# Preparation block: placement and issue time of the node-feature chunk loads, and the order of the rank-offset matmul

A Trainium2 kernel in raw Bass, reviewed for correctness before it was run.

## The reference

~~~python
import numpy as np
import jax
import jax.numpy as jnp
def _softmax(x, axis=-1):
    return jax.nn.softmax(x, axis=axis)
def _gelu(x):
    return jax.nn.gelu(x, approximate=True)
def _silu(x):
    return jax.nn.silu(x)
def _sigmoid(x):
    return jax.nn.sigmoid(x)
def _layernorm(x, axis=-1, eps=1e-05):
    m = jnp.mean(x, axis=axis, keepdims=True)
    v = jnp.var(x, axis=axis, keepdims=True)
    return (x - m) / jnp.sqrt(v + eps)
def _scatter_add(tgt, idx, src, axis=0):
    return tgt.at[idx].add(src)
def _segment_sum(src, seg, n):
    return jax.ops.segment_sum(src, seg, n)
kernel_name = 'mk_gnn_resnorm_d4_gnn_r8_725115'
def setup_inputs(seed: int=0):
    np.random.seed(seed)
    _w = jnp.asarray
    def _rec_inputs():
        import jax
        import jax.numpy as jnp
        _gk = jax.random.key(seed)
        x = -0.0003713 + 1 * jax.random.normal(jax.random.fold_in(_gk, 1), (12500, 128), jnp.float32)
        src = jax.random.randint(jax.random.fold_in(_gk, 2), (200000,), 0, 12500, jnp.int32)
        dst = jax.random.randint(jax.random.fold_in(_gk, 3), (200000,), 0, 12500, jnp.int32)
        _o = jnp.argsort(dst, stable=True)
        src = src[_o]
        dst = dst[_o]
        edge_weight = jax.random.uniform(jax.random.fold_in(_gk, 13), (200000,), jnp.float32, 0.0, 0.999998)
        return (x, src, dst, edge_weight)
    x, src, dst, edge_weight = _rec_inputs()
    def _L0_gnn_setup():
        import jax, jax.numpy as jnp
        import numpy as np
        N_NODES = 12500
        N_INCID = 250000
        HIDDEN = 128
        N_HE = 12500
        key = jax.random.key(seed)
        k1, k2, k3 = jax.random.split(key, 3)
        node_feats = jax.random.normal(k1, (N_NODES, HIDDEN), dtype=jnp.float32)
        hyperedge_index = jax.random.randint(k2, (2, N_INCID), 0, N_HE, dtype=jnp.int64)
        bound = float(np.sqrt(6.0 / (HIDDEN + 1)))
        W = jax.random.uniform(k3, (1, HIDDEN), dtype=jnp.float32, minval=-bound, maxval=bound)
        return {'node_feats': node_feats, 'hyperedge_index': hyperedge_index, 'num_hyperedges': N_HE, 'W': W}
    _L0_gnn_all = _L0_gnn_setup()
    _L0_gnn_in = {k: v for k, v in _L0_gnn_all.items() if k in ('W',)}
    del _L0_gnn_all
    def _L1_gnn_setup():
        import jax, jax.numpy as jnp
        import numpy as np
        LEAKY_SLOPE = 0.2
        N_NODES = 6250
        N_EDGES = 100000
        IN_DIM = 128
        OUT_DIM = 64
        HEADS = 4
        MLP_HID = 256
        MLP_OUT = 128
        def _gat_forward(node_embeddings, src, dst, W_n, a_src, a_dst, mlp_W1, mlp_b1, mlp_W2, mlp_b2):
            N = node_embeddings.shape[0]
            h = jnp.einsum('nc,hcd->nhd', node_embeddings, W_n)
            s_src = jnp.einsum('nhd,hd->nh', h, a_src)
            s_dst = jnp.einsum('nhd,hd->nh', h, a_dst)
            e = jax.nn.leaky_relu(s_src[src] + s_dst[dst], negative_slope=LEAKY_SLOPE)
            e_max = jax.ops.segment_max(e, dst, num_segments=N)
            ex = jnp.exp(e - e_max[dst])
            den = jax.ops.segment_sum(ex, dst, num_segments=N)
            m = h[src]
            num = jax.ops.segment_sum(ex[:, :, None] * m, dst, num_segments=N)
            safe_den = jnp.where(den > 0, den, 1.0)
            head_out = jax.nn.relu(num / safe_den[:, :, None])
            concat = head_out.reshape(N, -1)
            hidden = jax.nn.relu(concat @ mlp_W1 + mlp_b1)
            return hidden @ mlp_W2 + mlp_b2
        key = jax.random.key(seed)
        ks = jax.random.split(key, 10)
        node_embeddings = jax.random.normal(ks[0], (N_NODES, IN_DIM), dtype=jnp.float32)
        src = jax.random.randint(ks[1], (N_EDGES,), 0, N_NODES, dtype=jnp.int32)
        dst = jax.random.randint(ks[2], (N_EDGES,), 0, N_NODES, dtype=jnp.int32)
        W_n = jax.random.normal(ks[3], (HEADS, IN_DIM, OUT_DIM), dtype=jnp.float32) * (1.0 / np.sqrt(IN_DIM))
        a_src = jax.random.normal(ks[4], (HEADS, OUT_DIM), dtype=jnp.float32) * (1.0 / np.sqrt(OUT_DIM))
        a_dst = jax.random.normal(ks[5], (HEADS, OUT_DIM), dtype=jnp.float32) * (1.0 / np.sqrt(OUT_DIM))
        mlp_W1 = jax.random.normal(ks[6], (HEADS * OUT_DIM, MLP_HID), dtype=jnp.float32) * (1.0 / np.sqrt(HEADS * OUT_DIM))
        mlp_b1 = jnp.zeros((MLP_HID,), dtype=jnp.float32)
        mlp_W2 = jax.random.normal(ks[7], (MLP_HID, MLP_OUT), dtype=jnp.float32) * (1.0 / np.sqrt(MLP_HID))
        mlp_b2 = jnp.zeros((MLP_OUT,), dtype=jnp.float32)
        return {'node_embeddings': node_embeddings, 'src': src, 'dst': dst, 'W_n': W_n, 'a_src': a_src, 'a_dst': a_dst, 'mlp_W1': mlp_W1, 'mlp_b1': mlp_b1, 'mlp_W2': mlp_W2, 'mlp_b2': mlp_b2}
    _L1_gnn_all = _L1_gnn_setup()
    _L1_gnn_in = {k: v for k, v in _L1_gnn_all.items() if k in ('W_n', 'a_src', 'a_dst', 'mlp_W1', 'mlp_b1', 'mlp_W2', 'mlp_b2')}
    del _L1_gnn_all
    def _L2_gnn_setup():
        import jax, jax.numpy as jnp
        import numpy as np
        N_NODES = 6250
        N_EDGES = 100000
        IN_FEAT = 128
        OUT_FEAT = 128
        key = jax.random.key(seed)
        k1, k2, k3 = jax.random.split(key, 3)
        x = jax.random.normal(k1, (N_NODES, IN_FEAT), dtype=jnp.float32)
        edge_index = jax.random.randint(k2, (2, N_EDGES), 0, N_NODES, dtype=jnp.int32)
        limit = np.sqrt(6.0 / (IN_FEAT + OUT_FEAT)).astype(np.float32)
        W = jax.random.uniform(k3, (IN_FEAT, OUT_FEAT), minval=-limit, maxval=limit, dtype=jnp.float32)
        b = jnp.zeros((OUT_FEAT,), dtype=jnp.float32)
        return {'x': x, 'edge_index': edge_index, 'W': W, 'b': b}
    _L2_gnn_all = _L2_gnn_setup()
    _L2_gnn_in = {k: v for k, v in _L2_gnn_all.items() if k in ('W', 'b')}
    del _L2_gnn_all
    def _L3_gnn_setup():
        import jax, jax.numpy as jnp
        import numpy as np
        HID = 128
        N_NODES = 6250
        N_EDGES = 75000
        def _layernorm(x, gamma, beta, eps=1e-05):
            mu = jnp.mean(x, axis=-1, keepdims=True)
            var = jnp.var(x, axis=-1, keepdims=True)
            return (x - mu) * jax.lax.rsqrt(var + eps) * gamma + beta
        key = jax.random.key(seed)
        ks = jax.random.split(key, 12)
        d = HID
        s = lambda fan_in: 1.0 / np.sqrt(fan_in)
        return {'hidden': jax.random.normal(ks[0], (N_NODES, d), dtype=jnp.float32), 'edge_index': jax.random.randint(ks[1], (2, N_EDGES), 0, N_NODES, dtype=jnp.int32), 'edge_weight': jax.random.uniform(ks[2], (N_EDGES,), dtype=jnp.float32), 'We1': jax.random.uniform(ks[3], (2 * d + 1, d), jnp.float32, -s(2 * d + 1), s(2 * d + 1)), 'be1': jnp.zeros((d,), jnp.float32), 'We2': jax.random.uniform(ks[4], (d, d), jnp.float32, -s(d), s(d)), 'be2': jnp.zeros((d,), jnp.float32), 'Wu1': jax.random.uniform(ks[5], (2 * d, d), jnp.float32, -s(2 * d), s(2 * d)), 'bu1': jnp.zeros((d,), jnp.float32), 'Wu2': jax.random.uniform(ks[6], (d, d), jnp.float32, -s(d), s(d)), 'bu2': jnp.zeros((d,), jnp.float32), 'gamma': jnp.ones((d,), jnp.float32), 'beta': jnp.zeros((d,), jnp.float32)}
    _L3_gnn_all = _L3_gnn_setup()
    _L3_gnn_in = {k: v for k, v in _L3_gnn_all.items() if k in ('We1', 'be1', 'We2', 'be2', 'Wu1', 'bu1', 'Wu2', 'bu2', 'gamma', 'beta')}
    del _L3_gnn_all
    return {'x': x, 'src': src, 'dst': dst, 'edge_weight': edge_weight, 'L0_gnn_W': _L0_gnn_in['W'], 'L1_gnn_W_n': _L1_gnn_in['W_n'], 'L1_gnn_a_src': _L1_gnn_in['a_src'], 'L1_gnn_a_dst': _L1_gnn_in['a_dst'], 'L1_gnn_mlp_W1': _L1_gnn_in['mlp_W1'], 'L1_gnn_mlp_b1': _L1_gnn_in['mlp_b1'], 'L1_gnn_mlp_W2': _L1_gnn_in['mlp_W2'], 'L1_gnn_mlp_b2': _L1_gnn_in['mlp_b2'], 'L2_gnn_W': _L2_gnn_in['W'], 'L2_gnn_b': _L2_gnn_in['b'], 'L3_gnn_We1': _L3_gnn_in['We1'], 'L3_gnn_be1': _L3_gnn_in['be1'], 'L3_gnn_We2': _L3_gnn_in['We2'], 'L3_gnn_be2': _L3_gnn_in['be2'], 'L3_gnn_Wu1': _L3_gnn_in['Wu1'], 'L3_gnn_bu1': _L3_gnn_in['bu1'], 'L3_gnn_Wu2': _L3_gnn_in['Wu2'], 'L3_gnn_bu2': _L3_gnn_in['bu2'], 'L3_gnn_gamma': _L3_gnn_in['gamma'], 'L3_gnn_beta': _L3_gnn_in['beta']}
def reference(x, src, dst, edge_weight, L0_gnn_W, L1_gnn_W_n, L1_gnn_a_src, L1_gnn_a_dst, L1_gnn_mlp_W1, L1_gnn_mlp_b1, L1_gnn_mlp_W2, L1_gnn_mlp_b2, L2_gnn_W, L2_gnn_b, L3_gnn_We1, L3_gnn_be1, L3_gnn_We2, L3_gnn_be2, L3_gnn_Wu1, L3_gnn_bu1, L3_gnn_Wu2, L3_gnn_bu2, L3_gnn_gamma, L3_gnn_beta):
    import jax
    import jax.numpy as jnp
    def _L0_gnn_ref(node_feats, hyperedge_index, num_hyperedges, W):
        import jax, jax.numpy as jnp
        import numpy as np
        N_NODES = 12500
        N_INCID = 250000
        HIDDEN = 128
        N_HE = 12500
        node_idx = hyperedge_index[0]
        he_idx = hyperedge_index[1]
        gathered = node_feats[node_idx]
        scores = jnp.einsum('ed,d->e', gathered, W[0])
        seg_max = jax.ops.segment_max(scores, he_idx, num_segments=num_hyperedges)
        seg_max = jnp.where(jnp.isfinite(seg_max), seg_max, 0.0)
        w = jnp.exp(scores - seg_max[he_idx])
        denom = jax.ops.segment_sum(w, he_idx, num_segments=num_hyperedges)
        w_norm = w / jnp.maximum(denom, 1e-20)[he_idx]
        out = jax.ops.segment_sum(w_norm[:, None] * gathered, he_idx, num_segments=num_hyperedges)
        return out
    def _L1_gnn_ref(node_embeddings, src, dst, W_n, a_src, a_dst, mlp_W1, mlp_b1, mlp_W2, mlp_b2):
        import jax, jax.numpy as jnp
        import numpy as np
        LEAKY_SLOPE = 0.2
        N_NODES = 6250
        N_EDGES = 100000
        IN_DIM = 128
        OUT_DIM = 64
        HEADS = 4
        MLP_HID = 256
        MLP_OUT = 128
        def _gat_forward(node_embeddings, src, dst, W_n, a_src, a_dst, mlp_W1, mlp_b1, mlp_W2, mlp_b2):
            N = node_embeddings.shape[0]
            h = jnp.einsum('nc,hcd->nhd', node_embeddings, W_n)
            s_src = jnp.einsum('nhd,hd->nh', h, a_src)
            s_dst = jnp.einsum('nhd,hd->nh', h, a_dst)
            e = jax.nn.leaky_relu(s_src[src] + s_dst[dst], negative_slope=LEAKY_SLOPE)
            e_max = jax.ops.segment_max(e, dst, num_segments=N)
            ex = jnp.exp(e - e_max[dst])
            den = jax.ops.segment_sum(ex, dst, num_segments=N)
            m = h[src]
            num = jax.ops.segment_sum(ex[:, :, None] * m, dst, num_segments=N)
            safe_den = jnp.where(den > 0, den, 1.0)
            head_out = jax.nn.relu(num / safe_den[:, :, None])
            concat = head_out.reshape(N, -1)
            hidden = jax.nn.relu(concat @ mlp_W1 + mlp_b1)
            return hidden @ mlp_W2 + mlp_b2
        return _gat_forward(node_embeddings, src, dst, W_n, a_src, a_dst, mlp_W1, mlp_b1, mlp_W2, mlp_b2)
    def _L2_gnn_ref(x, edge_index, W, b):
        import jax, jax.numpy as jnp
        import numpy as np
        N_NODES = 6250
        N_EDGES = 100000
        IN_FEAT = 128
        OUT_FEAT = 128
        n = x.shape[0]
        loops = jnp.arange(n, dtype=edge_index.dtype)
        src = jnp.concatenate([edge_index[0], loops])
        dst = jnpp_concat = jnp.concatenate([edge_index[1], loops])
        deg = jax.ops.segment_sum(jnp.ones_like(dst, dtype=x.dtype), dst, num_segments=n)
        dinv = jnp.where(deg > 0, jax.lax.rsqrt(deg), 0.0)
        norm = dinv[src] * dinv[dst]
        h = x @ W
        msgs = h[src] * norm[:, None]
        out = jax.ops.segment_sum(msgs, dst, num_segments=n) + b
        return jax.nn.gelu(out, approximate=False)
    def _L3_gnn_ref(hidden, edge_index, edge_weight, We1, be1, We2, be2, Wu1, bu1, Wu2, bu2, gamma, beta):
        import jax, jax.numpy as jnp
        import numpy as np
        HID = 128
        N_NODES = 6250
        N_EDGES = 75000
        def _layernorm(x, gamma, beta, eps=1e-05):
            mu = jnp.mean(x, axis=-1, keepdims=True)
            var = jnp.var(x, axis=-1, keepdims=True)
            return (x - mu) * jax.lax.rsqrt(var + eps) * gamma + beta
        src, dst = (edge_index[0], edge_index[1])
        edge_inputs = jnp.concatenate([hidden[src], hidden[dst], edge_weight[:, None]], axis=1)
        h = jax.nn.gelu(edge_inputs @ We1 + be1, approximate=False)
        messages = h @ We2 + be2
        aggregated = jax.ops.segment_sum(messages, dst, num_segments=hidden.shape[0])
        u = jnp.concatenate([hidden, aggregated], axis=1)
        u = jax.nn.gelu(u @ Wu1 + bu1, approximate=False)
        updated = u @ Wu2 + bu2
        return _layernorm(hidden + updated, gamma, beta)
    edge_index = jnp.stack([src, dst])
    x = _layernorm(x + _L0_gnn_ref(x, edge_index, 12500, L0_gnn_W), axis=-1)
    x = _layernorm(x + _L1_gnn_ref(x, src, dst, L1_gnn_W_n, L1_gnn_a_src, L1_gnn_a_dst, L1_gnn_mlp_W1, L1_gnn_mlp_b1, L1_gnn_mlp_W2, L1_gnn_mlp_b2), axis=-1)
    x = _layernorm(x + _L2_gnn_ref(x, edge_index, L2_gnn_W, L2_gnn_b), axis=-1)
    x = _layernorm(x + _L3_gnn_ref(x, edge_index, edge_weight, L3_gnn_We1, L3_gnn_be1, L3_gnn_We2, L3_gnn_be2, L3_gnn_Wu1, L3_gnn_bu1, L3_gnn_Wu2, L3_gnn_bu2, L3_gnn_gamma, L3_gnn_beta), axis=-1)
    return x
_drawn_inputs = setup_inputs
def setup_inputs(seed=0):
    import zlib
    import numpy as np
    out = dict(_drawn_inputs(seed))
    spreads = {'L1_gnn_mlp_b1': (0.0, 0.1),
     'L1_gnn_mlp_b2': (0.0, 0.1),
     'L2_gnn_b': (0.0, 0.1),
     'L3_gnn_be1': (0.0, 0.1),
     'L3_gnn_be2': (0.0, 0.1),
     'L3_gnn_bu1': (0.0, 0.413),
     'L3_gnn_bu2': (0.0, 0.1),
     'L3_gnn_gamma': (1.0, 0.2),
     'L3_gnn_beta': (0.0, 0.1)}
    factors = {'edge_weight': 53.035}
    for name, (base, spread) in spreads.items():
        noise = np.random.default_rng([zlib.crc32(name.encode()), seed]).standard_normal(out[name].shape)
        drawn = base * np.exp(spread * noise) if base else spread * noise
        out[name] = jnp.asarray(drawn.astype(out[name].dtype))
    for name, factor in factors.items():
        out[name] = (out[name] * factor).astype(out[name].dtype)
    return out
~~~

## The kernel before

This version passed the check below.

Parts that the change does not touch are left out, as marked.

~~~python
from contextlib import ExitStack
import concourse.bass as bass
from concourse import mybir
F32 = mybir.dt.float32
BF16 = mybir.dt.bfloat16
I32 = mybir.dt.int32
U8 = mybir.dt.uint8
ALU = mybir.AluOpType
ACT = mybir.ActivationFunctionType
AX = mybir.AxisListType
P = 128
N = 12500
F = 128
E = 200000
H = 4
DH = 64
NT = -(-N // P)
NP = NT * P
NLAST = N - (NT - 1) * P
NB = 16
EB = NB * P
B = -(-E // EB)
ELAST = E - (B - 1) * EB
PAD_NODE = NP - 1
RANKS = N + 4 * P + 4
TILES = -(-E // P)
GR = -(-TILES // 4)
SIZE = [min(4, TILES - 4 * g) for g in range(GR)]
QB, BASE, REL = 64, 32, 0
DRANKS = NP + 2 * P
BIG = 1.0e30
SEED = 1597463007.0
RING = 8
APART = 6
FETCHED = ([NB * b + NB - 1 for b in range(3, 96, APART)], [NB * b + NB - 1 for b in range(6, 96, APART)])
DEEP = 3
W0, W1, XR = F + 1, H * DH + H + 1, F + 8
GX = 18
assert B <= P and ELAST % P == 64
# ... lines 40 to 43 left out
def prog(nc, a, out, stop=99, debug=False):
    kind = "ExternalOutput" if debug else "Internal"
    def dram(name, shape, dt):
        return nc.dram_tensor(name, shape, dt, kind=kind).ap()
    wcol_d = dram("wcol_d", (P, B * NB), F32)
    pen_d = dram("pen_d", (B * NB, P + 1), F32)
    rowpen_d = dram("rowpen_d", (2, B, NB), F32)
    lrrow_d = dram("lrrow_d", (B, EB), U8)
    base_d = dram("base_d", (B, NB), I32)
    rel_d = dram("rel_d", (B, NB), I32)
    qbase_d = dram("qbase_d", (B, NB // 4), I32)
    t0_d = dram("t0_d", (NP, W0), F32)
    t1_d = dram("t1_d", (NP, W1), F32)
    t2_d = dram("t2_d", (NP, F), F32)
# ... lines 58 to 63 left out
    with ExitStack() as top:
        def sb(name, shape, dt=F32, ctx=top):
            return ctx.enter_context(nc.sbuf_tensor(name, shape, dt))
# ... lines 67 to 75 left out
        s_far = [top.enter_context(nc.semaphore(f"s_far{i}")) for i in range(DEEP)]
# ... lines 77 to 84 left out
        s_g = [top.enter_context(nc.semaphore(f"s_ring{i}")) for i in range(RING)]
        s_in = [top.enter_context(nc.semaphore(f"s_in{i}")) for i in range(3)]
# ... lines 87 to 90 left out
        with ExitStack() as ctx:
            acc = sb("acc0", [P, 1, RANKS], F32, ctx)
            with nc.psum_tensor("hist", [NT, P], F32) as hist:
                with ExitStack() as ring:
                    rows = sb("rows0", [P, 32, 4, W0], F32, ring)
                    tables = dict(wcol=wcol_d, pen=pen_d, rowpen=rowpen_d, lrrow=lrrow_d, base=base_d, rel=rel_d, qbase=qbase_d,
                                  t0=t0_d, bd=bd_d, xp=xp_d)
                    prepare(nc, sb, acc, rows, wn, vs, consts, a, tables)
                    if stop <= 0:
                        return
                    for i, n in enumerate((16, 16, 16, 16, 8)):
                        consts["landed"][i] += 16 * n
                    edge_soft(nc, sb, 1, t0_d, acc, hist, dict(consts, rows=rows), d)
                    for i, n in enumerate((32, 32, 20, 20, 19)):
                        consts["landed"][i + 3] += 16 * n
                if debug:
                    dump(nc, acc[:, :, :].rearrange("p a r -> p (a r)"), dram("acc0_d", (P, RANKS), F32))
                if stop <= 1:
                    return
                node0(nc, sb, acc, wn, vs, consts, a, d)
        first.close()
        if stop <= 2:
            return
        big = sb("big", [P, 2, RANKS])
        edge_soft(nc, sb, H, t1_d, big, None, dict(consts, dn=dn, dinv=dinv, gout=gout), d)
        if debug:
            dump(nc, big[:, :, :].rearrange("p a r -> p (a r)"), dram("acc1_d", (P, 2 * RANKS), F32))
        if stop <= 3:
            return
        node1(nc, sb, big, dn, dinv, gout, consts, a, d)
        w = {n: sb(f"w_{n}", shape, dt) for n, shape, dt in (
            ("we", [P, 2, F], F32), ("be", [P, F], F32), ("bet", [P, F], F32), ("wu", [P, 2, F], F32), ("wu2", [P, F], F32),
            ("gam", [P, F], F32), ("V", [P, F], F32), ("wg", [P, F], F32), ("bg", [P, F], F32), ("bu1", [P, 1], F32), ("v9", [9, F], BF16), ("b3", [3, 4, F], BF16),
            ("one3", [3, P], BF16))}
        consts["flist"] = sb("flist", [33, max(map(len, FETCHED)) * P], I32)
        edge_light(nc, sb, "sum", t2_d, big, dict(consts, dn=dn, w=w, a=a), d)
        node2(nc, sb, big, dinv, w, consts, a, d)
        if stop <= 5:
            return
        edge_light(nc, sb, "mlp", t3_d, big, dict(consts, crow=a["L3_gnn_We1"][2 * F:2 * F + 1, :]), dict(d, dst=bd_d))
        node3(nc, sb, big, gout, w, consts, a, d, out)
def prepare(nc, sb, acc, rows, wn, vs, c, a, d):
    ident, iota, iotap, ones, idx, lr, regs, lrf, hi, lo, wb = (
        c[n] for n in ("ident", "iota", "iotap", "ones", "idx", "lr", "regs", "lrf", "hi", "lo", "wb"))
    full, QT = (B - 1) * EB, NB // 4
    CT, NC = 14, 7
    assert NT == CT * NC and 4 * GX + 4 * CT <= 4 * 32
    flat = rows[:, :, :, :].rearrange("p g t f -> p (g t) f")
    with ExitStack() as ctx:
        def s(name, shape, dt=F32):
            return sb(name, shape, dt, ctx)
        def sem(name):
            return ctx.enter_context(nc.semaphore(name))
        scratch = [acc[0:B, 0, k * EB:(k + 1) * EB] for k in range(6)]
        srci, srcf, dsti, dstf, wrow, hif = scratch
        hii, cum, start, rel = srci, srci, dsti, dstf
        srci, hii, dsti = srci.bitcast(I32), hii.bitcast(I32), dsti.bitcast(I32)
        xw = acc[:, 0, EB:2 * EB].rearrange("p (t f) -> p t f", f=F)
        lof = s("lof", [B, EB])
        ii, ip = s("ii", [P, P], I32), s("ip", [P, 1], I32)
        tri = s("tri", [P, P])
        prevl, nextf = s("prevl", [B, 1], I32), s("nextf", [B, 1], I32)
        pl = s("pl", [B, 2])
        pen = s("pen", [B, NB, P + 1])
        rowpen = s("rowpen", [B, 2, NB])
        bf, off = s("bf", [B, NB]), s("off", [B, 1])
        bi, ri, qi = s("bi", [B, NB], I32), s("ri", [B, NB], I32), s("qi", [B, QT], I32)
        lrb = s("lrb", [B, EB], U8)
        wcol = s("wcol", [P, B, NB])
        zero = s("zero", [P, 2 * XR])
        tail = s("tail", [P, 1, W0])
        wnT, a2 = s("wnT", [DH, H, F]), s("a2", [DH, 2, H])
        ti = [ctx.enter_context(nc.psum_tensor(f"ti{i}", [P, 4, P], F32)) for i in range(2)]
        tp = [ctx.enter_context(nc.psum_tensor(f"tp{i}", [P, 4, P], F32)) for i in range(2)]
        offp = ctx.enter_context(nc.psum_tensor("offp", [P, 1], F32))
        pv = ctx.enter_context(nc.psum_tensor("pv", [P, 2 * H], F32))
        side = ctx.enter_context(nc.psum_tensor("side", [P, 512], F32))
        wbp, zp, c0 = side[:, 0:F], side[0:B, F:F + 1], side[0:B, F + 1:F + 1 + NB]
        s_iota, s_made, s_idx, s_off, s_tp, s_ev = (sem(n) for n in ("s_iota", "s_made", "s_idx", "s_off", "s_tp", "s_ev"))
        s_src, s_dst, s_w = c["s_in"]
        s_st, s_rb, s_sc, s_wn = (sem(n) for n in ("s_st", "s_rb", "s_sc", "s_wn"))
        PAD, CONST, SRCF, HL, CUM, REST, BASES = range(1, 8)
        s_x, s_xo = [sem(f"s_x{i}") for i in range(4)], [sem(f"s_xo{i}") for i in range(2)]
        block = ctx.enter_context(nc.Block(no_gpsimd_drain=True))
        def main(t, x):
            return t[0:B - 2, :], x[0:(B - 2) * EB].rearrange("(b e) -> b e", e=EB)
        def last_rows(e, t, x, done):
            e.dma_start(t[B - 2:B - 1, :], x[(B - 2) * EB:full].rearrange("(b e) -> b e", b=1)).then_inc(done, 16)
            e.dma_start(t[B - 1:B, 0:ELAST], x[full:E].rearrange("(b e) -> b e", b=1)).then_inc(done, 16)
        def slot(c):
            n = CT if c < NC - 1 else CT - 1
            k = 4 * GX + CT * (c % 4)
            return flat[:, k:k + n, :], c * CT, n
        def load_x(e, c):
            x, t, n = slot(c)
            e.dma_start(x[:, :, 0:F], a["x"][t * P:(t + n) * P, :].rearrange("(t p) f -> p t f", p=P)).then_inc(s_x[c % 4], 16)
        @block.gpsimd
        def _(e):
            e.iota(ii[:, :], [[1, P]], base=0, channel_multiplier=0).then_inc(s_iota, 1)
            e.iota(ip[:, :], [[1, 1]], base=0, channel_multiplier=1).then_inc(s_iota, 1)
            for g in range(GX):
                b16, q = divmod(g, QT)
                e.wait_ge(s_idx, q + 1)
                for j in range(4):
                    t = 4 * q + j
                    e.indirect_dma_start(rows[:, g, j, 0:F], None, a["x"],
                                         bass.IndirectOffsetOnAxis(ap=idx[:, b16, t:t + 1].bitcast(I32), axis=0)
                                         ).then_inc(c["s_g"][g // 4], 16)
        @block.sync
        def _(e):
            e.dma_start(*main(srci, a["src"])).then_inc(s_src, 16)
            e.wait_ge(s_made, PAD)
            last_rows(e, srci, a["src"], s_src)
            e.dma_start(*main(dsti, a["dst"])).then_inc(s_dst, 16)
            last_rows(e, dsti, a["dst"], s_dst)
            x = a["dst"]
            e.dma_start(prevl[1:B - 1, :], x[0:full - EB].rearrange("(b e) -> b e", e=EB)[:, EB - 1:EB],
                        allow_slow_non_contiguous=True).then_inc(s_dst, 16)
            e.dma_start(prevl[B - 1:B, :], x[full - 1:full].rearrange("(b e) -> b e", b=1)).then_inc(s_dst, 16)
            e.dma_start(nextf[0:B - 2, :], x[EB:full].rearrange("(b e) -> b e", e=EB)[:, 0:1],
                        allow_slow_non_contiguous=True).then_inc(s_dst, 16)
            e.dma_start(nextf[B - 2:B - 1, :], x[full:full + 1].rearrange("(b e) -> b e", b=1)).then_inc(s_dst, 16)
            e.dma_start(*main(wrow, a["edge_weight"])).then_inc(s_w, 16)
            last_rows(e, wrow, a["edge_weight"], s_w)
            for table, w in ((d["bd"], F), (d["xp"], XR)):
                e.dma_start(table[NP:DRANKS, :].rearrange("(p k) f -> p (k f)", p=P), zero[:, 0:2 * w]).then_inc(s_st, 16)
            e.wait_ge(s_made, CUM)
            e.dma_start(d["pen"].rearrange("(b t) e -> b t e", t=NB), pen[:, :, :]).then_inc(s_st, 16)
            e.wait_ge(s_made, BASES)
            for k in range(2):
                e.dma_start(d["rowpen"][k], rowpen[:, k, :]).then_inc(s_st, 16)
            e.dma_start(d["lrrow"], lrb[:, :]).then_inc(s_st, 16)
            e.wait_ge(s_ev, QT)
            e.dma_start(d["wcol"], wcol[:, :, :].rearrange("p b t -> p (b t)")).then_inc(s_st, 16)
            for k in range(NC):
                x, t, n = slot(k)
                e.wait_ge(s_sc, k + 1)
                e.dma_start(d["t0"][t * P:(t + n) * P, :].rearrange("(t p) f -> p t f", p=P), x).then_inc(s_xo[k % 2], 16)
                if 0 <= k - 1 < NC - 4:
                    e.wait_ge(s_xo[(k - 1) % 2], 16 * ((k - 1) // 2 + 1))
                    load_x(e, k + 3)
            e.wait_ge(s_sc, NC + 1)
            e.dma_start(d["t0"][(NT - 1) * P:NP, :].rearrange("(t p) f -> p t f", p=P), tail[:, :, :]).then_inc(s_st, 16)
            for i in range(2):
                e.wait_ge(s_xo[i], 16 * len(range(i, NC, 2)))
            e.wait_ge(s_st, 16 * 8)
        @block.scalar
        def _(e):
            e.wait_ge(s_src, 48)
            e.dma_start(wb[:, :], a["L0_gnn_W"][0:1, :].broadcast_to([P, F])).then_inc(s_x[0], 16)
            for k in range(4):
                load_x(e, k)
            e.wait_ge(s_made, PAD)
            e.dma_start(tail[0:NLAST, 0, 0:F], a["x"][(NT - 1) * P:N, :]).then_inc(s_x[1], 16)
            e.dma_start(wnT[:, :, :], a["WnT"]).then_inc(s_wn, 16)
            e.dma_start(a2[:, :, :], a["aT"]).then_inc(s_wn, 16)
            e.dma_start(wn[:, :, :], a["L1_gnn_W_n"].rearrange("h c d -> c h d")).then_inc(s_rb, 16)
            for k in range(4 * QT):
                m, q = divmod(k, QT)
                e.wait_ge(s_tp, QT + k + 1)
                e.copy((wcol, hi, lo, lrf)[m][:, :, 4 * q:4 * q + 4], tp[k % 2][:, :, 0:B].rearrange("p t b -> p b t")).then_inc(s_ev, 1)
            e.wait_ge(s_made, BASES)
            for n, x in (("base", bi), ("rel", ri), ("qbase", qi)):
                e.dma_start(d[n], x[:, :]).then_inc(s_rb, 16)
            e.wait_ge(s_rb, 64)
            for row, n in ((REL, "rel"), (BASE, "base"), (QB, "qbase")):
                x = d[n].rearrange("(o b) t -> o (b t)", o=1)
                e.dma_start(regs[row:row + 1, 0:x.shape[1]], x).then_inc(s_rb, 16)
            e.wait_ge(s_rb, 112)
        @block.tensor
        def _(e):
            e.wait_ge(s_made, CONST)
            e.wait_ge(s_made, SRCF)
            for q in range(QT):
                if q >= 2:
                    e.wait_ge(s_idx, q - 1)
                for j in range(4):
                    t = 4 * q + j
                    last = e.transpose(ti[q % 2][:, j, 0:B], srcf[:, t * P:(t + 1) * P], ident[0:B, 0:B])
                last.then_inc(s_tp, 1)
            e.wait_ge(s_wn, 32)
            for h in range(H):
                for k in range(2):
                    last = e.matmul(pv[:, k * H + h:k * H + h + 1], wnT[:, h, :], a2[:, k, h:h + 1], start=True, stop=True)
            last.then_inc(s_off, 1)
            for k in range(4 * QT):
                m, q = divmod(k, QT)
                if k == 0:
                    e.wait_ge(s_w, 48)
                if k == QT:
                    e.wait_ge(s_made, HL)
                if k == 3 * QT:
                    e.wait_ge(s_made, CUM)
                    e.matmul(offp[0:B, :], tri[0:B, 0:B], cum[:, EB - 1:EB], start=True, stop=True).then_inc(s_off, 1)
                    e.wait_ge(s_made, REST)
                if k >= 2:
                    e.wait_ge(s_ev, k - 1)
                for j in range(4):
                    t = 4 * q + j
                    last = e.transpose(tp[k % 2][:, j, 0:B], (wrow, hif, lof, rel)[m][:, t * P:(t + 1) * P], ident[0:B, 0:B])
                last.then_inc(s_tp, 1)
        @block.vector
        def _(e):
            for t, pad in ((srci, 0), (dsti, PAD_NODE), (wrow, 0.0)):
                e.memset(t[B - 2:B, ELAST:EB], pad)
            e.memset(prevl[:, :], -1)
            e.memset(nextf[:, :], PAD_NODE)
            e.memset(zero[:, :], 0.0)
            e.memset(tail[:, :, :], 0.0)
            e.memset(zp, 0.0)
            e.drain().then_inc(s_made, 1)
            e.wait_ge(s_iota, 2)
            e.tensor_copy(iota[:, :], ii[:, :])
            e.tensor_copy(iotap[:, :], ip[:, :])
            e.memset(ones[:, :], 1.0)
            e.memset(c["eps"][:, :], 1e-5)
            e.drain()
            one_hot(e, ident[:, :], iota[:, :], iotap[:, 0:1])
            e.tensor_scalar(tri[:, :], iota[:, :], iotap[:, 0:1], None, ALU.is_gt)
            e.drain().then_inc(s_made, 1)
            e.wait_ge(s_src, 48)
            e.tensor_copy(srcf, srci)
            e.drain().then_inc(s_made, 1)
            for q in range(QT):
                e.wait_ge(s_tp, q + 1)
                e.tensor_copy(idx[:, :, :].bitcast(I32)[:, :, 4 * q:4 * q + 4], ti[q % 2][:, :, 0:B].rearrange("p t b -> p b t"))
                e.drain().then_inc(s_idx, 1)
            e.wait_ge(s_dst, 16 * 7)
            e.tensor_copy(dstf, dsti)
            e.tensor_scalar(hii, dsti, 7, None, ALU.arith_shift_right)
            e.tensor_copy(pl[:, 0:1], prevl[:, :])
            e.tensor_copy(pl[:, 1:2], nextf[:, :])
            e.drain()
            e.tensor_copy(hif, hii)
            e.tensor_tensor(start[:, 1:EB], dstf[:, 1:EB], dstf[:, 0:EB - 1], ALU.not_equal)
            e.tensor_tensor(start[:, 0:1], dstf[:, 0:1], pl[:, 0:1], ALU.not_equal)
            e.drain()
            e.scalar_tensor_tensor(lof[:, :], hif, -float(P), dstf, ALU.mult, ALU.add)
            e.drain().then_inc(s_made, 1)
            e.tensor_tensor_scan(cum, start, zp.broadcast_to([B, EB]), 0.0, ALU.add, ALU.max)
            st = start.rearrange("b (t e) -> b t e", e=P)
            e.tensor_scalar(pen[:, :, 0:P], st, -2.0 * BIG, BIG, ALU.mult, ALU.add)
            e.tensor_scalar(pen[:, 0:NB - 1, P:P + 1], st[:, 1:NB, 0:1], -2.0 * BIG, BIG, ALU.mult, ALU.add)
            e.tensor_tensor(pl[:, 0:1], pl[:, 1:2], dstf[:, EB - 1:EB], ALU.not_equal)
            e.drain()
            e.tensor_scalar(pen[:, NB - 1, P:P + 1], pl[:, 0:1], -2.0 * BIG, BIG, ALU.mult, ALU.add)
            ct = cum.rearrange("b (t e) -> b t e", e=P)
            e.tensor_copy(c0, ct[:, :, 0])
            e.drain().then_inc(s_made, 1)
            e.tensor_tensor(rel.rearrange("b (t e) -> b t e", e=P), ct, c0.unsqueeze(2).broadcast_to([B, NB, P]), ALU.subtract)
            e.drain().then_inc(s_made, 1)
            e.tensor_copy(lrb[:, :], rel)
            e.tensor_reduce(rowpen[:, 0, :], pen[:, :, 0:P], AX.X, ALU.min)
            e.tensor_reduce(rowpen[:, 1, :], pen[:, :, 1:P + 1], AX.X, ALU.min)
            e.wait_ge(s_off, 2)
            e.tensor_copy(off[:, :], offp[0:B, :])
            e.drain()
            e.tensor_scalar(bf[:, :], ct[:, :, 0], off[:, 0:1], -1.0, ALU.add, ALU.add)
            e.drain()
            e.tensor_copy(bi[:, :], bf[:, :])
            bq = bf[:, :].rearrange("b (q j) -> b q j", j=4)
            e.tensor_copy(qi[:, :], bq[:, :, 0])
            e.tensor_tensor(ri[:, :].rearrange("b (q j) -> b q j", j=4), bq,
                            bq[:, :, 0:1].broadcast_to([B, QT, 4]), ALU.subtract)
            e.drain().then_inc(s_made, 1)
            def score(x, n):
                e.tensor_tensor(xw[:, 0:n, :], x[:, :, 0:F], wbp.unsqueeze(1).broadcast_to([P, n, F]), ALU.mult)
                e.drain()
                e.tensor_reduce(x[:, :, F:F + 1], xw[:, 0:n, :], AX.X, ALU.add)
                return e.drain()
            e.wait_ge(s_x[0], 32)
            e.tensor_copy(wbp, wb[:, :])
            e.drain()
            for k in range(NC):
                x, t, n = slot(k)
                e.wait_ge(s_x[k % 4], 16 * (k // 4 + 1 + (k % 4 < 2)))
                score(x, n).then_inc(s_sc, 1)
            score(tail, 1).then_inc(s_sc, 1)
            e.wait_ge(s_off, 1)
            e.tensor_copy(vs[:, :], pv[:, :])
            e.wait_ge(s_ev, 4 * QT)
            for x in (lrf, hi):
                e.memset(x[64:P, B - 1, ELAST // P:ELAST // P + 1], 200.0)
                e.memset(x[:, B - 1, ELAST // P + 1:NB], 200.0)
            e.drain()
            e.tensor_copy(lr[:, :, :], lrf[:, :, :])
            for q in range(4):
                e.wait_ge(c["s_g"][q], 16 * 16)
                score(flat[:, 16 * q:16 * q + 16, :], 16)
    for i, n in enumerate((3, 7, 3)):
        c["come"][i] += 16 * n
def dump(nc, src, dst):
    with nc.semaphore("s_dump" + dst.tensor.name) as s, nc.Block() as block:
        @block.sync
        def _(e):
            e.dma_start(dst, src).then_inc(s, 16)
            e.wait_ge(s, 16)
def load_values(nc, engine, ap, most):
    _, v = nc.values_load_multi_w_load_instructions(ap, engines=(engine,), min_val=0, max_val=most,
                                                    skip_runtime_bounds_check_because="no rank is above N")
    return v
def edge_light(nc, sb, mode, table, acc, c, d):
    mlp = mode == "mlp"
    NR, NS, ND, NW = RING, 4, 4, 2
    PE, DVE, SP = mybir.EngineType.PE, mybir.EngineType.DVE, mybir.EngineType.SP
    NQ = NB // 4
    with ExitStack() as ctx:
        def s(name, shape, dt=F32):
            return sb(f"{name}_{mode}", shape, dt, ctx)
        def ps(name, shape):
            return ctx.enter_context(nc.psum_tensor(f"{name}_{mode}", shape, F32))
        def sem(name):
            return ctx.enter_context(nc.semaphore(f"{name}_{mode}"))
        rows = s("rows", [P, NR, 4, F])
        idx, lr, regs = c["idx"], c["lr"], c["regs"]
        lanes = ([], FETCHED[1]) if mlp else FETCHED
        lane = {t: (q, k) for q, tiles in enumerate(lanes) for k, t in enumerate(tiles)}
        S = s("S", [P, NS, 4, P])
        zb = s("zb", [P, 512], BF16)
        iop = ps("iop", [P, 2, P])
        pn = [ps(f"pn{i}", [P, 512]) for i in range(2)]
        if mlp:
            lrb = s("lrb", [P, NW, EB], U8)
            w = s("w", [P, B, NB])
            crowb = s("crowb", [P, F])
            dw = s("dw", [P, ND, 4, F])
            ST = s("ST", [P, 2, 4, P])
            pre = [ps(f"pre{i}", [P, 4, P]) for i in range(2)]
            s_base = sem("s_base")
            s_edge = [sem(f"s_edge{i}") for i in range(NW)]
            s_dw = [sem(f"s_dw{i}") for i in range(ND)]
            s_st, s_ex, s_pre, s_gelu = sem("s_st"), sem("s_ex"), sem("s_pre"), sem("s_gelu")
        else:
            we2, we2T = s("we2", [P, F]), s("we2T", [P, F])
            be2, be9, betc, buc = s("be2", [P, 1]), s("be9", [P, 9]), s("betc", [P, 1]), s("buc", [P, 1])
            bu2, be3 = s("bu2", [3, F]), s("be3", [3, F])
            v9, v9r, v9p = s("v9", [9, F]), s("v9r", [9, F]), s("v9p", [9, 3, F], BF16)
            mask, degf, deg = s("mask", [9, 6]), s("degf", [NT, P]), s("deg", [NT, 3, P], BF16)
            pw = ps("pw", [P, 4, P])
            s_w, s_dd, s_p, s_pv = sem("s_w"), sem("s_dd"), sem("s_p"), sem("s_pv")
            many = [len(tiles) for tiles in lanes]
            fcol, fidx = s("fcol", [P, sum(many)]), s("fidx", [sum(many), P], I32)
            px = ps("px", [P, P])
            s_fx = sem("s_fx")
        flist = c["flist"]
        frow = [s(f"frow{q}", [P, DEEP, F]) for q in range(2)]
        s_far, before = [c["s_in"], c["s_far"]], [list(c["come"]), list(c["far"])]
        s_g, landed = c["s_g"], list(c["landed"])
        s_init, s_S, s_mm, s_add = sem("s_init"), sem("s_S"), sem("s_mm"), sem("s_add")
        block = ctx.enter_context(nc.Block(no_gpsimd_drain=True))
# ... lines 441 to 459 left out
        def _(e):
# ... lines 461 to 492 left out
            for g in range(GR):
                b, q = divmod(g, NQ)
                if q == 0:
                    if b >= NW:
                        e.wait_ge(s_ex, (b - NW + 1) * NQ)
                    e.dma_start(lrb[:, b % NW, :], d["lrrow"][b:b + 1, :].broadcast_to([P, EB])).then_inc(s_edge[b % NW], 16)
                    r0 = load_values(nc, SP, regs[BASE:BASE + 1, b * NB:(b + 1) * NB], N)
                if g >= ND:
# ... lines 501 to 588 left out
        def _(e):
# ... lines 590 to 685 left out
            def add(g, r0):
                e.drain()
                e.wait_ge(s_mm, g + 1)
                w = acc[:, 1, bass.ds(r0, 4 * P)]
                e.tensor_tensor(w, w, pn[g % 2][:, :], ALU.add).then_inc(s_add, 1)
            lag = 2 if mlp else 1
# ... lines 692 to 716 left out
CHAIN = ("score", "scoreT", "scan1", "row1", "scanI", "col1", "scan2", "row2", "scanJ", "col2", "scan3", "exp",
         "sum1", "row3", "scanT", "col3", "sum2", "row4", "scanK", "col4", "norm", "wT", "wc")
def edge_soft(nc, sb, heads, table, acc, hist, c, d):
    gat = heads > 1
    GB, last_sizes = (8, [7]) if gat else (16, [8, 8, 8, 5, 5, 5])
    TB = 4 * GB
    sizes = [GB] * ((GR - sum(last_sizes)) // GB) + last_sizes
    NBAT = len(sizes)
# ... lines 725 to 728 left out
    wid = H * DH if gat else F
    width = W1 if gat else W0
    NR, NS, LB = 2 * GB, 2 if gat else 4, 8
    AHEAD = NR - 2
    STEPS, ROOT = 6, 28
    count = [TB if gat else min(4 * n, TILES - 4 * f) for f, n in zip(first, sizes)]
    fetched = [min(4 * n, TILES - 4 * f) for f, n in zip(first, sizes)]
    PE, DVE, SP = mybir.EngineType.PE, mybir.EngineType.DVE, mybir.EngineType.SP
    ident, ones, idx, lr, regs = c["ident"], c["ones"], c["idx"], c["lr"] if heads > 1 else c["lrf"], c["regs"]
    with ExitStack() as ctx:
        def s(name, shape, dt=F32):
            return sb(f"{name}_h{heads}", shape, dt, ctx)
        def ps(name, shape):
            return ctx.enter_context(nc.psum_tensor(f"{name}_h{heads}", shape, F32))
        def sem(name):
            return ctx.enter_context(nc.semaphore(f"{name}_h{heads}"))
        rows = s("rows", [P, NR, 4, width]) if gat else c["rows"]
        early = 0 if gat else GX
        S = s("S", [P, NS, 4, P])
        zb = s("zb", [P, 512], BF16)
# ... lines 749 to 775 left out
        if gat:
            lrb = s("lrb", [P, 2, LB * P], U8)
            dw = s("dw", [P, 2, TB, 3 * H // 2])
            ST = s("ST", [P, 2, 4, P], BF16)
# ... lines 780 to 784 left out
        else:
            ho, lo = s("ho", [P, 2, 4, NT], BF16), s("lo1", [P, 2, 4, P], BF16)
            xw = s("xw", [P, 4 * (GX - GB), F])
            s_zero = sem("s_zero")
            HEAD, NUMBER = 44, GR - sum(last_sizes)
            cnt, ne, cum, local, pos, away, node, ntri = (s(n, [NT, P]) for n in
                                                          ("cnt", "ne", "cum", "local", "pos", "away", "node", "ntri"))
            lrh, off = s("lrh", [NT, P], BF16), s("off", [NT, 2])
            nump = ps("np", [P, 512])
            s_ho, s_hm, s_num, s_off, s_lrn = (sem(n) for n in ("s_ho", "s_hm", "s_num", "s_off", "s_lrn"))
        s_gb = [sem(f"s_gb{i}") for i in range(2)]
        s_pen = [sem(f"s_pen{i}") for i in range(2)]
# ... lines 797 to 802 left out
        def landed(b):
            if NBAT - b < len(last_sizes):
                return signal(b), c["landed"][b - NBAT] + 16 * fetched[b]
            own = [fetched[k] if gat else max(0, fetched[k] - max(0, 4 * GX - 4 * first[k])) for k in range(b % 2, b + 1, 2)]
            return signal(b), 16 * sum(own)
        def own_tiles(g):
# ... lines 809 to 863 left out
        def _(e):
            def caps(b):
                R, L = count[b] * heads, lines[b]
# ... lines 867 to 871 left out
            def exps(b):
                R = count[b] * heads
# ... lines 874 to 877 left out
            def weights(b):
                R = count[b] * heads
# ... lines 880 to 892 left out
            for i in range(-STEPS, GR):
# ... lines 894 to 896 left out
                for b, step in stages(i):
                    if step == 0:
                        caps(b)
                    if step == 0 and b == 0 and not gat:
                        e.wait_ge(s_init, 1)
                        for k in range(0, RANKS, 512):
                            n = min(512, RANKS - k)
                            last = e.copy(acc[:, 0, k:k + n], zb[:, 0:n])
                        last.then_inc(s_zero, 1)
                    if step == 2:
# ... lines 907 to 912 left out
        def _(e):
# ... lines 914 to 986 left out
            def number():
                e.matmul(hist[:, :], zb[:, 0:NT], zb[:, 0:P], start=False, stop=True).then_inc(s_hm, 1)
                e.wait_ge(s_num, 1)
                last = cum[:, P - 1:P]
                e.matmul(nump[0:1, 0:NT], last, ntri[:, 0:NT], start=True, stop=True)
                e.matmul(nump[0:NT, P:P + 1], ntri[:, 0:NT], last, start=True, stop=True)
                e.matmul(nump[0:NT, P + 1:P + 2], ones[0:NT, 0:NT], last, start=True, stop=True).then_inc(s_off, 1)
                e.wait_ge(s_num, 3)
                for k, t in enumerate((cnt, pos, node)):
                    last = e.transpose(nump[:, P + 8 + k * NT:P + 8 + (k + 1) * NT], t[:, :], ident[0:NT, 0:NT])
                last.then_inc(s_off, 1)
            for i in range(-AHEAD if gat else -STEPS, GR):
                todo = stages(i)
# ... lines 1000 to 1022 left out
        def _(e):
# ... lines 1024 to 1026 left out
            if gat:
                e.memset(acc[:, :, :], 0.0)
            e.memset(whole.I[:, :], -BIG)
            e.memset(whole.T[:, :], 0.0)
# ... lines 1031 to 1050 left out
            def chain_first(b, step):
# ... lines 1052 to 1054 left out
                if step == 0:
                    sg, ng = landed(b)
                    if ng > 0:
                        e.wait_ge(sg, ng)
                    if not gat and b == GX // GB and GX % GB:
                        e.wait_ge(c["s_g"][GX // 4], 16 * 4 * (GX % 4))
                        x = rows[:, GB:GX, :, :].rearrange("p g t f -> p (g t) f")
                        n0 = 4 * (GX - GB)
                        e.tensor_tensor(xw[:, 0:n0, :], x[:, :, 0:F], c["wb"][:, :].unsqueeze(1).broadcast_to([P, n0, F]), ALU.mult)
                        e.drain()
# ... lines 1065 to 1189 left out
            def number():
# ... lines 1191 to 1198 left out
                e.drain()
                e.tensor_tensor_scan(cum[:, :], ne[:, :], ne[:, :], 0.0, ALU.add, ALU.max)
                e.drain().then_inc(s_num, 1)
                e.tensor_tensor(local[:, :], cum[:, :], ne[:, :], ALU.mult)
                e.drain()
                e.tensor_scalar(lrh[:, :], local[:, :], -1.0, None, ALU.add)
                e.drain().then_inc(s_num, 1)
                e.wait_ge(s_off, 1)
                e.tensor_copy(n["rb"][:, :], nump[0:1, 0:NT])
                e.tensor_copy(off[:, :], nump[0:NT, P:P + 2])
                e.drain()
                e.tensor_scalar(pos[:, :], cum[:, :], off[:, 0:1], None, ALU.add)
                e.drain()
                e.tensor_tensor(away[:, :], node[:, :], pos[:, :], ALU.subtract)
# ... lines 1213 to 1221 left out
                e.drain().then_inc(s_num, 1)
                e.wait_ge(s_off, 2)
                for k, x in enumerate(("degn", "grank", "gnode")):
                    e.tensor_copy(n[x][:, :], nump[:, P + 8 + k * NT:P + 8 + (k + 1) * NT])
# ... lines 1226 to 1245 left out
            def add(g, r0):
# ... lines 1247 to 1250 left out
                if g == first[batch[g]]:
                    v = acc[:, :, bass.ds(r0, 1)]
                    e.tensor_tensor(v, v, alpha[:, :].unsqueeze(2), ALU.mult)
                    e.drain()
                w = acc[:, :, bass.ds(r0, 4 * P)]
                e.tensor_tensor(w, w, pn[g % 2][:, :, :], ALU.add).then_inc(s_add, 1)
            if gat:
# ... lines 1258 to 1289 left out
UNITS = -(-NT // 4)
# ... lines 1291 to 1303 left out
def node0(nc, sb, acc, wn, vs, c, a, d):
    ACTE = mybir.EngineType.Activation
    ident = c["ident"]
    with ExitStack() as ctx:
        def s(name, shape, dt=F32):
            return sb(f"n0_{name}", shape, dt, ctx)
        def ps(name, shape):
            return ctx.enter_context(nc.psum_tensor(f"n0_{name}", shape, F32))
        def sem(name):
            return ctx.enter_context(nc.semaphore(f"n0_{name}"))
# ... lines 1314 to 1332 left out
        block = ctx.enter_context(nc.Block(no_gpsimd_drain=True))
        def load_x(e, u):
            t, n = unit(u)
            e.dma_start(xi[u % 3][:, 0:n, :], d["x"][t * P:(t + n) * P, :].rearrange("(t p) f -> p t f", p=P)).then_inc(s_in[u % 3], 16)
# ... lines 1337 to 1341 left out
        def _(e):
            for u in range(3):
                load_lr(e, u)
                load_x(e, u)
            for i in range(UNITS + 3):
                if i + 3 < UNITS:
                    e.wait_ge(s_y, i + 1)
                    load_x(e, i + 3)
                    load_lr(e, i + 3)
                u = i - 3
# ... lines 1352 to 1417 left out
        def _(e):
            e.activation(warm[:, :], c["eps"][:, :], ACT.Sqrt, bias=c["eps"][:, 0:1])
            def window(u):
# ... lines 1421 to 1424 left out
                for j in range(n):
                    last = e.copy(win[u % 2][:, j, :], acc[:, 0, bass.ds(r0[j], P)])
                last.then_inc(s_win, 1)
            def deviate(u):
# ... lines 1429 to 1524 left out
def node1(nc, sb, big, dn, dinv, gout, c, a, d):
    ident = c["ident"]
    with ExitStack() as ctx:
        def s(name, shape, dt=F32):
            return sb(f"n1_{name}", shape, dt, ctx)
        def ps(name, shape):
            return ctx.enter_context(nc.psum_tensor(f"n1_{name}", shape, F32))
        def sem(name):
            return ctx.enter_context(nc.semaphore(f"n1_{name}"))
# ... lines 1534 to 1699 left out
CHUNKS = [range(sum(SIZES3[:k]), sum(SIZES3[:k + 1])) for k in range(len(SIZES3))]
LEAD = 2
# ... lines 1702 to 1706 left out
def node2(nc, sb, big, dinv, w, c, a, d):
    ident = c["ident"]
    with ExitStack() as ctx:
        def s(name, shape, dt=F32):
            return sb(f"n2_{name}", shape, dt, ctx)
        def ps(name, shape):
            return ctx.enter_context(nc.psum_tensor(f"n2_{name}", shape, F32))
        def sem(name):
            return ctx.enter_context(nc.semaphore(f"n2_{name}"))
# ... lines 1716 to 1885 left out
def node3(nc, sb, big, gout, w, c, a, d, out):
    ident = c["ident"]
    with ExitStack() as ctx:
        def s(name, shape, dt=F32):
            return sb(f"n3_{name}", shape, dt, ctx)
        def ps(name, shape):
            return ctx.enter_context(nc.psum_tensor(f"n3_{name}", shape, F32))
        def sem(name):
            return ctx.enter_context(nc.semaphore(f"n3_{name}"))
# ... lines 1895 to 2095 left out
_INS = ["x", "src", "dst", "edge_weight", "L0_gnn_W", "L1_gnn_W_n", "L1_gnn_a_src", "L1_gnn_a_dst",
# ... lines 2097 to 2099 left out
STOP, DEBUG = 99, False
def kernel(**inputs):
# ... lines 2102 to 2106 left out
    for name in _INS:
        v = np.ascontiguousarray(inputs[name])
        arrays[f"in_{name}"] = v
        a[name] = nc.dram_tensor(f"in_{name}", v.shape, mybir.dt.from_np(v.dtype), kind="ExternalInput").ap()
    wt = np.ascontiguousarray(np.transpose(np.asarray(inputs["L1_gnn_W_n"]), (2, 0, 1)))
    arrays["in_WnT"] = wt
    a["WnT"] = nc.dram_tensor("in_WnT", wt.shape, F32, kind="ExternalInput").ap()
# ... lines 2114 to 2116 left out
    a["aT"] = nc.dram_tensor("in_aT", at.shape, F32, kind="ExternalInput").ap()
    out = nc.dram_tensor("out_0", (N, F), F32, kind="ExternalOutput").ap()
# ... lines 2119 to 2122 left out
~~~

## The change

The preparation block streams the node features through SBUF in seven chunks to add a score column and write the `t0` table. The change gives chunks 4, 5 and 6 buffers of their own in regions of `acc` whose edge scratch is already dead. Their loads can then start early instead of waiting for an earlier chunk to be stored. It also moves the rank-offset matmul ahead of the attention-vector matmuls and the transposes, so that the vector engine gets its block offsets sooner.

~~~diff
--- before.py
+++ after.py
@@ -178,10 +178,13 @@
             e.dma_start(t[B - 2:B - 1, :], x[(B - 2) * EB:full].rearrange("(b e) -> b e", b=1)).then_inc(done, 16)
             e.dma_start(t[B - 1:B, 0:ELAST], x[full:E].rearrange("(b e) -> b e", b=1)).then_inc(done, 16)
         def slot(c):
             n = CT if c < NC - 1 else CT - 1
-            k = 4 * GX + CT * (c % 4)
-            return flat[:, k:k + n, :], c * CT, n
+            k = 4 * GX + CT * c
+            if c < 4:
+                return flat[:, k:k + n, :], c * CT, n
+            r = (2, 4, 5)[c - 4] * EB
+            return acc[:, 0, r:r + n * W0].rearrange("p (t f) -> p t f", f=W0), c * CT, n
         def load_x(e, c):
             x, t, n = slot(c)
             e.dma_start(x[:, :, 0:F], a["x"][t * P:(t + n) * P, :].rearrange("(t p) f -> p t f", p=P)).then_inc(s_x[c % 4], 16)
         @block.gpsimd
@@ -215,21 +218,23 @@
             for table, w in ((d["bd"], F), (d["xp"], XR)):
                 e.dma_start(table[NP:DRANKS, :].rearrange("(p k) f -> p (k f)", p=P), zero[:, 0:2 * w]).then_inc(s_st, 16)
             e.wait_ge(s_made, CUM)
             e.dma_start(d["pen"].rearrange("(b t) e -> b t e", t=NB), pen[:, :, :]).then_inc(s_st, 16)
+            load_x(e, 4)
             e.wait_ge(s_made, BASES)
             for k in range(2):
                 e.dma_start(d["rowpen"][k], rowpen[:, k, :]).then_inc(s_st, 16)
             e.dma_start(d["lrrow"], lrb[:, :]).then_inc(s_st, 16)
+            e.wait_ge(s_tp, 2 * QT)
+            load_x(e, 5)
+            e.wait_ge(s_tp, 3 * QT)
+            load_x(e, 6)
             e.wait_ge(s_ev, QT)
             e.dma_start(d["wcol"], wcol[:, :, :].rearrange("p b t -> p (b t)")).then_inc(s_st, 16)
             for k in range(NC):
                 x, t, n = slot(k)
                 e.wait_ge(s_sc, k + 1)
                 e.dma_start(d["t0"][t * P:(t + n) * P, :].rearrange("(t p) f -> p t f", p=P), x).then_inc(s_xo[k % 2], 16)
-                if 0 <= k - 1 < NC - 4:
-                    e.wait_ge(s_xo[(k - 1) % 2], 16 * ((k - 1) // 2 + 1))
-                    load_x(e, k + 3)
             e.wait_ge(s_sc, NC + 1)
             e.dma_start(d["t0"][(NT - 1) * P:NP, :].rearrange("(t p) f -> p t f", p=P), tail[:, :, :]).then_inc(s_st, 16)
             for i in range(2):
                 e.wait_ge(s_xo[i], 16 * len(range(i, NC, 2)))
@@ -267,8 +272,10 @@
                 for j in range(4):
                     t = 4 * q + j
                     last = e.transpose(ti[q % 2][:, j, 0:B], srcf[:, t * P:(t + 1) * P], ident[0:B, 0:B])
                 last.then_inc(s_tp, 1)
+            e.wait_ge(s_made, CUM)
+            e.matmul(offp[0:B, :], tri[0:B, 0:B], cum[:, EB - 1:EB], start=True, stop=True).then_inc(s_off, 1)
             e.wait_ge(s_wn, 32)
             for h in range(H):
                 for k in range(2):
                     last = e.matmul(pv[:, k * H + h:k * H + h + 1], wnT[:, h, :], a2[:, k, h:h + 1], start=True, stop=True)
@@ -279,10 +286,8 @@
                     e.wait_ge(s_w, 48)
                 if k == QT:
                     e.wait_ge(s_made, HL)
                 if k == 3 * QT:
-                    e.wait_ge(s_made, CUM)
-                    e.matmul(offp[0:B, :], tri[0:B, 0:B], cum[:, EB - 1:EB], start=True, stop=True).then_inc(s_off, 1)
                     e.wait_ge(s_made, REST)
                 if k >= 2:
                     e.wait_ge(s_ev, k - 1)
                 for j in range(4):
@@ -341,9 +346,9 @@
             e.drain().then_inc(s_made, 1)
             e.tensor_copy(lrb[:, :], rel)
             e.tensor_reduce(rowpen[:, 0, :], pen[:, :, 0:P], AX.X, ALU.min)
             e.tensor_reduce(rowpen[:, 1, :], pen[:, :, 1:P + 1], AX.X, ALU.min)
-            e.wait_ge(s_off, 2)
+            e.wait_ge(s_off, 1)
             e.tensor_copy(off[:, :], offp[0:B, :])
             e.drain()
             e.tensor_scalar(bf[:, :], ct[:, :, 0], off[:, 0:1], -1.0, ALU.add, ALU.add)
             e.drain()
@@ -365,9 +370,9 @@
                 x, t, n = slot(k)
                 e.wait_ge(s_x[k % 4], 16 * (k // 4 + 1 + (k % 4 < 2)))
                 score(x, n).then_inc(s_sc, 1)
             score(tail, 1).then_inc(s_sc, 1)
-            e.wait_ge(s_off, 1)
+            e.wait_ge(s_off, 2)
             e.tensor_copy(vs[:, :], pv[:, :])
             e.wait_ge(s_ev, 4 * QT)
             for x in (lrf, hi):
                 e.memset(x[64:P, B - 1, ELAST // P:ELAST // P + 1], 200.0)
~~~

## The check

The check is the build for the chip, then a run in the instruction-level simulator with its race detector on. The run must end, and the outputs must be finite and agree with the reference within bounds. The ways it can end:

A. it passes
B. a data race: two accesses to the same memory (SBUF, PSUM or DRAM) that nothing orders, a PSUM bank conflict among them
C. a semaphore race: a wait that different increments can meet, or an increment or clear that is not ordered with a wait and can change what the wait sees
D. deadlock or hang: instructions wait on each other for ever, whether the build finds the cycle, the simulator stops, or the run times out
E. NaN or inf turns up in an output or on the way
F. wrong values: finite, but they differ from the reference by more than the check allows
G. a read of memory that was never written or still holds another tile's data, or an access out of bounds
H. the build refuses the kernel: no space, an operand or instruction that the hardware rules do not allow, or a check of the builder such as low-precision accumulation
I. the chip stops the program with an error

## The review, before the run

**New buffers.** `acc` has 13016 columns, and the six scratch regions of 2048 take 12288. Chunks 4, 5 and 6 go to regions 2, 4 and 5. They need 14·129 = 1806, 1806 and 13·129 = 1677 columns, so each fits its region. `xw` is region 1 and overlaps none of them. Chunks 0 to 3 use tiles 72 to 127 of `flat`, past the 72 gathered ones.

**Reuse of dead scratch.**
- Region 2 (`dsti`/`start`): the last readers are the scan and the two `pen` instructions that take `st`. All precede the drain that raises `s_made` to CUM = 5, and sync waits for CUM before `load_x(e, 4)`. The original loads were consumed behind `s_dst` at 112. Safe.
- Region 4 (`wrow`): the PE reads it in k = 0..3, after which `s_tp` is 8 = 2·QT. Sync waits for that. Safe.
- Region 5 (`hif`): the PE reads it in k = 4..7, after which `s_tp` is 12 = 3·QT. The vector read for `lof` precedes HL. Safe.

**Offset matmul.** `cum` and `tri` are ready at CUM. `s_off` now reaches 1 for `offp` and 2 for `pv`, both from the PE in order, and the vector waits are swapped to match. `offp` and `pv` are separate PSUM tensors.

**Deadlock.** Before CUM the vector engine needs `s_tp` only up to QT, and the PE delivers that before its new wait. The scalar copies do not need BASES until all 16 are done. Sync's waits on `s_tp` at 8 and 12 depend on the PE and scalar, and on vector counts up to CUM, which sync's wait for BASES already covers. No cycle found.

**Stores.** `s_xo` is now waited on only for its totals, 64 and 48. `s_st` still gets eight increments of 16. Every column stored to `t0` is written by the load or by the score.

**Load semaphores `s_x`.** These deserve the least trust. There are still four, chosen by `s_x[c % 4]`, although chunk 4's load can now be in flight together with those of chunks 0 to 3.
- `s_x[0]` gets 16 each from `wb`, chunk 0 and chunk 4. The vector engine waits for 32 before copying `wb` and scoring chunk 0.
- `s_x[1]` gets 16 each from chunk 1, `tail` and chunk 5. The wait for chunk 1 is 32.
- `s_x[2]` gets 16 each from chunk 2 and chunk 6. The wait for chunk 2 is 16.

In the old code `load_x(e, k + 3)` came after `s_sc >= k + 1` with k ≥ 1. The vector engine had therefore already passed the first wait on that semaphore. The removed lines carried that ordering as well as the buffer reuse.

Now `load_x(e, 4)` follows only CUM. Before CUM the vector engine waits on `s_iota`, `s_src`, `s_tp` and `s_dst`, never on `s_x`. Nothing makes chunk 0 or `wb` land before chunk 4 is issued on another queue. The value 32 can come from `wb` plus chunk 4 while chunk 0 is still landing, or from chunk 0 plus chunk 4 while `wb` is.

The `s_tp` gates stand before chunks 5 and 6, not before chunk 4, so they do not help `s_x[0]`. Through `s_ev` alone they show that the scalar engine's loads were issued, not that they completed. They also follow the PE's `s_wn` wait, which covers `wnT` and `a2`, issued behind those loads on the same queue.

The Trainium skill, page "DMA: Bandwidth & Descriptors", says completions of one issuing queue are not in order. It also says two transfers in flight on one semaphore can pass a wait before the earlier has landed, and asks for one semaphore per in-flight slot. In timing the early loads probably land first, so the values would likely be right. The defect is that different increments can meet the wait, and a race detector looks for that. The same gap leaves the score's read of chunk 0 unordered with its load, so a data-race report is the second possibility.

**Numerics.** The arithmetic is unchanged.

Chances: A 12%, B 9%, C 74%, D 1%, E 0.5%, F 1%, G 1%, H 1%, I 0.5%.

Forecast: C

## The result

The version failed with a semaphore race.

~~~text
SemaphoreRace: DVE (I-576) waits for semaphore $124 s_x0 >= 32, which can be met by Activation (I-341) (incremented it to 16), Activation (I-342) (incremented it to 32) and also by Activation (I-342) (incremented it to 32), SP (I-308) (incremented it to 48): on hardware the wait may pass after either.
~~~

## The repair

A later version passed the same check. Against the failing version:

~~~diff
--- before.py
+++ after.py
@@ -213,26 +213,29 @@
             e.dma_start(nextf[0:B - 2, :], x[EB:full].rearrange("(b e) -> b e", e=EB)[:, 0:1],
                         allow_slow_non_contiguous=True).then_inc(s_dst, 16)
             e.dma_start(nextf[B - 2:B - 1, :], x[full:full + 1].rearrange("(b e) -> b e", b=1)).then_inc(s_dst, 16)
             e.dma_start(*main(wrow, a["edge_weight"])).then_inc(s_w, 16)
             last_rows(e, wrow, a["edge_weight"], s_w)
             for table, w in ((d["bd"], F), (d["xp"], XR)):
                 e.dma_start(table[NP:DRANKS, :].rearrange("(p k) f -> p (k f)", p=P), zero[:, 0:2 * w]).then_inc(s_st, 16)
             e.wait_ge(s_made, CUM)
             e.dma_start(d["pen"].rearrange("(b t) e -> b t e", t=NB), pen[:, :, :]).then_inc(s_st, 16)
+            e.wait_ge(s_x[0], 32)
             load_x(e, 4)
             e.wait_ge(s_made, BASES)
             for k in range(2):
                 e.dma_start(d["rowpen"][k], rowpen[:, k, :]).then_inc(s_st, 16)
             e.dma_start(d["lrrow"], lrb[:, :]).then_inc(s_st, 16)
             e.wait_ge(s_tp, 2 * QT)
+            e.wait_ge(s_x[1], 32)
             load_x(e, 5)
             e.wait_ge(s_tp, 3 * QT)
+            e.wait_ge(s_x[2], 16)
             load_x(e, 6)
             e.wait_ge(s_ev, QT)
             e.dma_start(d["wcol"], wcol[:, :, :].rearrange("p b t -> p (b t)")).then_inc(s_st, 16)
             for k in range(NC):
                 x, t, n = slot(k)
                 e.wait_ge(s_sc, k + 1)
                 e.dma_start(d["t0"][t * P:(t + n) * P, :].rearrange("(t p) f -> p t f", p=P), x).then_inc(s_xo[k % 2], 16)
             e.wait_ge(s_sc, NC + 1)
             e.dma_start(d["t0"][(NT - 1) * P:NP, :].rearrange("(t p) f -> p t f", p=P), tail[:, :, :]).then_inc(s_st, 16)
~~~

## Which parts matter

Each of these was run through the same check:

- only the part of the repair at lines 222 to 222 (from `load_x(e, 4)`) of the failing version: failed with a semaphore race, as before
- only the part of the repair at lines 228 to 230 (from `load_x(e, 5)`) of the failing version: failed with a semaphore race, as before

## Why

The fault shown is that chunk 4 shares the load semaphore `s_x[0]` with `wb` and chunk 0. After the change, nothing orders chunk 4's load after those two have landed.

`load_x` raises `s_x[c % 4]`, so `s_x[0]` gets three increments of 16:
- the scalar engine's `wb` load,
- its chunk 0 load,
- the sync engine's `load_x(e, 4)`.

The vector engine runs `e.wait_ge(s_x[0], 32)` before `e.tensor_copy(wbp, wb[:, :])`. For chunk 0 it waits for 16·(0 + 1 + 1) = 32 again. Both waits mean "`wb` and chunk 0 have landed".

The tool message fits this. `wb` and chunk 0 are the only Activation increments of `s_x[0]`, in that program order, so I-341 is `wb` and I-342 is chunk 0. I-308 is the only SP increment, chunk 4. The two sets printed are `wb` with chunk 0, and chunk 0 with chunk 4. In the second set the wait passes while `wb` is still in flight. The message does not say which of the two waits for 32 is I-576.

`load_x(e, 4)` stands only behind `e.wait_ge(s_made, CUM)`. The vector engine reaches CUM through waits on `s_iota`, `s_src`, `s_tp` and `s_dst`, none of them on `s_x`. So chunk 4 can be issued before the scalar engine's loads have completed.

In the version before, `load_x(e, k + 3)` first ran at k = 1, after `e.wait_ge(s_sc, k + 1)` had shown that chunks 0 and 1 were scored. The vector engine had then already passed its waits for 32 on `s_x[0]` and `s_x[1]`. Giving chunks 4 to 6 their own buffers made the wait for the earlier store unnecessary. The same removal also took away the order between increments.

The other two shared semaphores have these increments and waits:
- `s_x[1]` gets chunk 1, `tail` and chunk 5, and the wait for chunk 1 is 32.
- `s_x[2]` gets chunk 2 and chunk 6, and the wait for chunk 2 is 16.

The `s_tp` gates protect the scratch regions. They stand before chunks 5 and 6, not before chunk 4.

The repair adds three waits on the sync engine: `e.wait_ge(s_x[0], 32)`, `e.wait_ge(s_x[1], 32)` and `e.wait_ge(s_x[2], 16)`, each before the load that shares that semaphore. When sync passes one, every earlier increment has arrived, and the shared load has not been issued. The vector engine's first wait on that semaphore can then be met by one set only.

This cures the fault, because the loads are now really ordered. It does not merely hide the message. The waits cannot hang: the scalar engine issues those loads after only `s_src` and PAD, and neither depends on the new waits.

Both parts are needed. The first wait alone still failed with a semaphore race, and so did the other two alone. The second result fits `s_x[0]`, which that run left unguarded. The first leaves a race on `s_x[1]`, `s_x[2]` or both. The messages of those runs are not printed, and the second and third waits were not run apart, so their separate need is not shown.

The swap of the `s_off` waits, the moved `offp` matmul and the new `acc` regions are unchanged in the passing version. They are not the cause. Giving chunks 4 to 6 semaphores of their own, with their waits adjusted, should also work and would keep the loads earliest (not run).

## On a chip

It can do harm on a chip: the vector engine could copy a stale `wb` or score a chunk that has not fully landed, and so a wrong score column could be stored to `t0`. This rests on the Trainium skill's page "DMA: Bandwidth & Descriptors", which reports stale data on trn2 when two transfers in flight share one semaphore. How often the timing here would allow it was not run; the late issue of chunk 4 may make it rare.

## The review in hindsight

The review named the cause and the right letter. The deciding step was to list the increments per semaphore and then ask what the removed lines had ordered: "The removed lines carried that ordering as well as the buffer reuse." It backed this by naming the vector engine's waits before CUM and noting that none is on `s_x`.

Its second combination, "from chunk 0 plus chunk 4 while `wb` is", is the one the tool printed. The run with only the first wait confirms that `s_x[0]` was not the only unsafe semaphore.

One remark was an unmeasured guess: "In timing the early loads probably land first, so the values would likely be right." The code makes it plausible, since chunk 4 is issued only after the vector engine's work up to CUM, but no run shows the timing, and the verdict did not need it.

## What to carry to other kernels

When a change gives reused buffers space of their own and drops the wait that guarded the reuse, check what else that wait ordered, above all the increments of a semaphore the transfers still share. For each such semaphore, list every increment that can be in flight and ask whether a different subset, parts of a transfer's 16 included, reaches the awaited value. Where one does, it is enough to wait for the full count of the earlier transfers before issuing the next transfer, or to give each in-flight transfer its own semaphore. Repeat this for every semaphore in the set, because here guarding only `s_x[0]` still failed.
